# A change to a kernel

A Trainium2 kernel in raw Bass. Each change is traced through the code before it is run; then its result is given, and at the end why.

## The inputs

From the reference program:

~~~python
kernel_name = 'mk_conv_attn_hybrid_d2_conv_nhwc256_r2_672dbb'
~~~

The reference program's inputs, by name, type and shape:

~~~text
x: float32 [4, 32, 32, 128]
L0_conv_v_w: float32 [128, 256]
L0_conv_v_b: float32 [256]
L0_conv_qd_w: float32 [128, 144]
L0_conv_qd_b: float32 [144]
L0_conv_qs_w: float32 [128, 72]
L0_conv_qw_w: float32 [128, 72]
L0_conv_qw_b: float32 [72]
L0_conv_out_w: float32 [256, 128]
L0_conv_out_b: float32 [128]
L0_conv_prior: float32 [1, 1, 1, 1, 9, 2]
L0_conv_dscale: float32 [1, 1, 1, 8, 1, 1]
L1_attn_W_x: float32 [256, 128]
L1_attn_b_x: float32 [256]
L1_attn_W_slice: float32 [32, 32]
L1_attn_b_slice: float32 [32]
L1_attn_W_temp: float32 [1, 32]
L1_attn_b_temp: float32 [1]
L1_attn_W_out: float32 [128, 256]
L1_attn_b_out: float32 [128]
L1_ffn_Wr: float32 [128, 8]
L1_ffn_br: float32 [8]
L1_ffn_ln_g: float32 [8, 128]
L1_ffn_ln_b: float32 [8, 128]
L1_ffn_W1: float32 [8, 128, 512]
L1_ffn_b1: float32 [8, 512]
L1_ffn_W2: float32 [8, 512, 128]
L1_ffn_b2: float32 [8, 128]
~~~

## The kernel

This version passes the check below. Parts that the changes do not touch are left out, as marked.

~~~python
from contextlib import ExitStack
from collections import namedtuple
import concourse.bass as bass
from concourse import mybir
F32 = mybir.dt.float32
I32 = mybir.dt.int32
U32 = mybir.dt.uint32
ALU = mybir.AluOpType
ACT = mybir.ActivationFunctionType
AX = mybir.AxisListType.X
P = 128
B, HH, WW, C = 4, 32, 32, 128
N = HH * WW
NT = N // P
TILES = B * NT
G, GC, K = 8, 32, 9
NI, NU, NV = 2, 2, 3
NA = NU * NV
AK = NA * K
HALF_ROWS = 64
GRID = 32
NJ = 2
SETS = 86
SET_TILES = NI * NA
CHUNK_SETS = (18, 18, 18, 16, 16)
CHUNK = max(CHUNK_SETS)
CHUNK_FIRST = (0, 18, 36, 54, 70)
PARTS = 2
PAIRS = ((5, 4), (5, 4), (5, 4), (4, 4), (4, 4))
DEPTH = 4
AM = SETS // NJ * NV
KINDS = 2 + NU
IMAGES_GROUPS = B * G
COLS = 4 * G * K
QN = SET_TILES * G * K
COLUMN_STEPS = NT + (SET_TILES - NT) // 2
# ... lines 37 to 39 left out
HG, S, DH = 4, 32, 32
# ... lines 41 to 45 left out
TOP = 2
ROWS = TOP * NT + E - 1
TURNS = (ROWS + 3) // 4
CHUNKS = (0, 8, 16, ROWS)
RING = 4
GROUP_SLOTS = PARTS * len(CHUNK_SETS)
SLOTS = G * GROUP_SLOTS
LAST = IMAGES_GROUPS * GROUP_SLOTS
ALL_CHUNKS = LAST // PARTS
PREP_SLOTS = 22
# ... lines 56 to 65 stand in the diff
TURN_SLOT, JOIN_SLOT = 10, 12
PE_STEPS = {9: ("turn_tn",), 11: ("temps",), 16: ("logits0",), 17: ("logits1",), 18: ("logits2",), 19: ("logits3",),
# ... lines 68 to 91 stand in the diff
LATE_WIDE = 8
LATE_LOADS = {1: (4,), 2: (5,), 3: (6,), 4: (7, 8, 9, 10, 11), 7: (12, 13), **{i: (i + 6,) for i in range(8, ROWS - 6)}}
# ... lines 94 to 99 stand in the diff
conv_consts weights_turned ffn_turned turned_copied ln_cols_copied setup_done weights_joined joined_copied
biases_joined own_wait
x_transposed x_copied out_bias_added gn_chain channel_stats group_mean spread group_var group_std normalised
differenced columns_summed columns_biased values_copied sigmoid_done position_chain edges_taken edge_chain
# ... lines 104 to 110 stand in the diff
max_chain max_done exp_done norm_chain scale_done e_turned e_copied diagonal_made slice_sums sums_copied
eid_summed bdE_done M_summed M_copied
attn_out attn_added en_chain en_stats1 en_std1 en_stats2 en_std2 en_ready
# ... lines 114 to 120 stand in the diff
"""
# ... lines 122 to 127 stand in the diff
def prep_steps(table, slot):
    return [(b, step) for b in range(1, B) for when, step in table if PREP_SLOTS * (b - 1) + when == slot]
def turn_of(b, slot):
    slots = TURN_ROWS_SLOTS if b < B - 1 else LAST_TURN_SLOTS
    return [q for q in range(TURNS) if slots[q] == slot]
def tile_slots(b):
    return LATE_TILE_SLOTS if b == LATE else TILE_SLOTS
# ... lines 135 to 138 left out
def gelu_of(b, slot):
    slots = LATE_GELU_SLOTS if b == LATE else TILE_SLOTS
# ... lines 141 to 143 left out
def pick_slot(b):
    return LATE_PICK_SLOT if b == LATE else PICK_SLOT
def add_slot(b):
    return LATE_ADD_SLOT if b == LATE else ADD_SLOT
def works(b, slot):
    return [(image, at) for image, at in ((b - 2, slot + SLOTS), (b - 1, slot)) if image >= 0]
def tail_works(slot):
    return [(B - 1, slot + TAIL_FIRST), (LATE, slot + SLOTS)]
def last_of(table, slot):
    return [step for when, step in table if when < slot][-1:]
def share_of(slot, first, slots, count):
    at = slot - first
    return range(count * at // slots, count * (at + 1) // slots) if 0 <= at < slots else range(0)
def conv_attn_moe(nc, t_in, out):
    x_d = t_in["x"].rearrange("b h w c -> (b h w) c").rearrange("(b t p) c -> b p t c", t=NT, p=P)
    out_d = out.rearrange("b h w c -> (b h w) c").rearrange("(b t p) c -> b p t c", t=NT, p=P)
    with ExitStack() as ctx:
# ... lines 161 to 172 left out
        token_dram = nc.dram_tensor("token_rows", [TOP * N + ROWS * P, C], F32, kind="Internal").ap()
        values_dram = nc.dram_tensor("group_values", [B, G, N, GC], F32, kind="Internal").ap()
# ... lines 175 to 179 left out
        wv = sb("wv", [C, G * GC])
        qbias = sb("qbias", [P, COLS])
        vbias = sb("vbias", [P, G * GC])
        prior_b = sb("prior_b", [P, K, 2])
        dscale_b = sb("dscale_b", [P, G])
        outw = sb("outw", [P, G, C])
# ... lines 186 to 216 left out
        earlier = sb("earlier", [P, P])
# ... lines 218 to 222 left out
        ysb = sb("ysb", [P, DEPTH, CHUNK, NU, GRID])
# ... lines 224 to 228 left out
        at = [0]
# ... lines 230 to 261 left out
        at[0] = 0
        tn_tok = part(NT * C).rearrange("p (t c) -> p t c", t=NT)
        tnT = part(N)
# ... lines 265 to 275 left out
        at[0] = 0
# ... lines 277 to 285 left out
        at[0] = REGION - ROWS * C - ROWS * P - 2 * HID
# ... lines 287 to 308 left out
        def turned_rows(b, i):
            return xsT[:, i, :] if b < B - 1 else last_xsT[:, i, :]
# ... lines 311 to 343 left out
        scale_col = sb("scale_col", [P, 2, ROWS])
        shift_col = sb("shift_col", [P, 2, ROWS])
# ... lines 346 to 354 left out
        ps = ctx.enter_context(nc.psum_tensor("ps", [P, 8, 512], F32))
        def grid_of(bank):
            return ps[:, bank, 512 - GRID:512]
# ... lines 358 to 369 left out
        def hidden_bank(b, i):
            return LATE_HIDDEN_BANKS[i] if b == LATE else 6 if b < LATE else i % 4
        def expert_bank(b, i):
            return LATE_EXPERT_BANKS[i] if b == LATE else 7 if b < LATE else 4 + i % 2
# ... lines 374 to 377 left out
        def ring_part(b, i, w):
            if b == B - 1:
                return tail_ring[i % RING][:, w, :]
            if b == LATE and i >= LATE_WIDE:
# ... lines 382 to 384 left out
        def ring_done(b, i):
            if b == LATE and i >= LATE_WIDE:
# ... lines 387 to 390 left out
                return ring_loaded[r], LATE * len(range(r, ROWS, RING)) + LATE_WIDE // RING + use + 1
            return ring_loaded[i % RING], b * len(range(i % RING, ROWS, RING)) + i // RING + 1
        tiles_loaded = (s.tiles_loaded_0, s.tiles_loaded_1, s.tiles_loaded_2)
# ... lines 394 to 402 left out
        def rows_of(ig):
            return rowstage[:, ig, :, :] if ig < 2 else rw[:, ig % 2, :, :]
# ... lines 405 to 409 left out
        def chunk_of(ch):
            cc = ch % len(CHUNK_SETS)
            return ch // len(CHUNK_SETS), CHUNK_FIRST[cc], CHUNK_SETS[cc]
        def wait_taken(eng, slots):
            eng.wait_ge(s.a_taken, slots - LIFTED[slots])
            if LIFTED[slots]:
                eng.wait_ge(s.a_lifted, LIFTED[slots])
# ... lines 417 to 422 left out
        loads = {"conv": 0, "rest": 0}
        @block.sync
        def _(sp):
            def load(dst, src, which="rest"):
                loads[which] += 1
                sp.dma_start(dst, src).then_inc(s.weights_loaded if which == "rest" else s.conv_weights_loaded, 16)
            def bc(ap, n, rows=P):
                return ap.rearrange("(o n) -> o n", o=1).broadcast_to([rows, n])
            def load_conv_weights():
                nk = G * K
                load(wd_raw, t_in["L0_conv_qd_w"], "conv")
                load(wq[:, 2 * nk:3 * nk], t_in["L0_conv_qs_w"], "conv")
                load(wq[:, 3 * nk:4 * nk], t_in["L0_conv_qw_w"], "conv")
                load(wv[:, :], t_in["L0_conv_v_w"], "conv")
                load(bd_raw, bc(t_in["L0_conv_qd_b"], 2 * nk), "conv")
                load(prior_b[:, :, :].rearrange("p k d -> p (k d)"),
                     bc(t_in["L0_conv_prior"].rearrange("a b c d k x -> (a b c d k x)"), 2 * K), "conv")
# ... lines 440 to 451 stand in the diff
                    load(ws_raw[h * S:(h + 1) * S, :].rearrange("p (j d) -> p j d", j=HG),
                         t_in["L1_attn_W_slice"].rearrange("g (o d) -> g o d", o=1).broadcast_to([S, HG, DH]))
                load(lng, t_in["L1_ffn_ln_g"])
                load(lnb, t_in["L1_ffn_ln_b"])
                load(b1_raw, t_in["L1_ffn_b1"].rearrange("e (j p) -> (e j) p", p=P))
                load(boutb_b[:, :], bc(t_in["L1_attn_b_out"], C))
                load(bx_b[:, :], bc(t_in["L1_attn_b_x"], 256))
                with nc.allow_non_contiguous_dma(reason="bias columns of a few hundred numbers"):
                    load(bx_col[:, :], t_in["L1_attn_b_x"].rearrange("(h p) -> p h", p=P))
                    for h in range(HG):
                        load(bslice_raw[h * S:(h + 1) * S, :], t_in["L1_attn_b_slice"].rearrange("(p o) -> p o", o=1))
                        load(wt_col[h * S:(h + 1) * S, :], t_in["L1_attn_W_temp"].rearrange("o p -> p o"))
                load(btemp_col[:, :], bc(t_in["L1_attn_b_temp"], 1))
                load(wr[:, :], t_in["L1_ffn_Wr"])
                load(br_b[:, :], bc(t_in["L1_ffn_br"], E))
                for j in range(NT // 4):
                    load(b2[32 * j:32 * j + E, :], t_in["L1_ffn_b2"])
                sp.wait_ge(s.sort_consts, 5)
                sp.dma_start(sorted_dram.rearrange("(i p) c -> p i c", p=P),
                             zeros[:, 0:C].rearrange("p (o c) -> p o c", o=1).broadcast_to([P, ROWS, C]))\
                  .then_inc(s.rows_zeroed, 16)
                sp.dma_start(last_dram.rearrange("(i p) c -> p i c", p=P),
                             zeros[:, :].rearrange("p (o c) -> p o c", o=1).broadcast_to([P, ROWS, C + 1]))\
                  .then_inc(s.last_zeroed, 16)
            def store_values(b):
                sp.wait_ge(s.columns_biased, COLUMN_STEPS * b + 1)
                sp.wait_ge(s.values_copied, (NT - 1) * (b + 1))
                for g in range(G):
                    sp.dma_start(values_dram[b][g].rearrange("(t p) c -> p t c", p=P),
                                 v_sb[:, :, g * GC:(g + 1) * GC]).then_inc(s.values_stored, 16)
# ... lines 482 to 484 left out
            def load_rows_of(ig):
# ... lines 486 to 488 left out
                if ig >= 4:
                    sp.wait_ge(s.x_away, len(CHUNK_SETS) * (ig - 1))
                    sp.wait_ge(s.y_ready, NU * len(CHUNK_SETS) * (ig - 1))
# ... lines 492 to 494 left out
            def load_values(ig):
# ... lines 496 to 498 left out
                if ig >= 2:
                    sp.wait_ge(s.out_summed, ig - 1)
                for j in range(4):
                    sp.dma_start(vd[j * GRID:(j + 1) * GRID, ig % 2, :, :].rearrange("p x c -> p (x c)"),
                                 values_dram[b][g].rearrange("(y x) c -> y (x c)", x=GRID))\
                      .then_inc(values_loaded[ig % 2], 16)
            def store_image(b):
                sp.wait_ge(s.rows_added, TOP * NT * (b + 1))
                sp.dma_start(out_d[b], image(b)).then_inc(s.image_stored, 16)
            def load_choices():
                sp.wait_ge(s.rows_scattered, 16 * ROWS)
                sp.wait_ge(s.rows_added, TOP * NT * (B - 1))
                both = picked[:, :, :].rearrange("p (k t) c -> p k t c", k=TOP)
                rows = token_dram[0:TOP * N, :].rearrange("(k t p) c -> p k t c", k=TOP, p=P)
                for h in range(2):
                    half = slice(h * NT // 2, (h + 1) * NT // 2)
                    for c in range(TOP):
                        sp.dma_start(both[:, c, half, :], rows[:, c, half, :]).then_inc(choices_loaded[h], 16)
                for h in range(2):
                    half = slice(h * NT // 2, (h + 1) * NT // 2)
                    sp.wait_ge(s.rows_added, TOP * NT * (B - 1) + TOP * NT // 2 * (h + 1))
# ... lines 520 to 539 left out
            def load_experts():
                sp.wait_ge(s.out_summed, IMAGES_GROUPS)
                for e in range(E):
                    sp.dma_start(resident[:, e, 0, :], t_in["L1_ffn_W1"][e]).then_inc(s.experts_resident, 16)
# ... lines 544 to 546 left out
            def load_rows(b):
                sp.wait_ge(s.rows_sorted, 16 * TOP * NT * (b + 1))
# ... lines 549 to 555 left out
            def store_rows_out(b, q):
                sp.wait_ge(s.expert_copied, ROWS * b + CHUNKS[q + 1])
                if b:
                    sp.wait_ge(s.rows_picked, 16 * TOP * NT * b)
# ... lines 560 to 611 left out
        def _(pl):
# ... lines 613 to 632 left out
            pl.iota(grid_i, pattern=[[1, GRID]], base=0, channel_multiplier=0).then_inc(s.constants_made, 1)
# ... lines 634 to 636 left out
            for u in range(NU):
# ... lines 638 to 678 left out
            def number_tokens():
                pl.wait_ge(s.a_summed, LAST)
                pl.iota(counted, pattern=[[P, TOP * NT + ROWS]], base=1, channel_multiplier=1).then_inc(s.number_chain, 1)
# ... lines 682 to 684 left out
                pl.tensor_copy(last_xn[:, :, C], unowned[:, 0:TOP * NT]).then_inc(s.tokens_numbered, 1)
# ... lines 686 to 692 left out
            def pick_rows(b, m):
                if m == 0:
                    pl.wait_ge(s.expert_stored, 16 * 3 * (b + 1))
                    if b:
                        pl.wait_ge(s.rows_added, TOP * NT * b)
# ... lines 698 to 700 left out
            def side(b, slot):
                for b_, at in (works(b, slot) if b < B else tail_works(slot)):
                    for m in share_of(at, SORT_SLOT, SORT_SLOTS, TOP * NT):
                        sort_rows(b_, m)
                    if b_ == B - 1:
                        for i in tile_of(b_, at):
# ... lines 707 to 713 stand in the diff
                if first == 0:
                    wait_rows(pl, ig)
                if ch >= DEPTH:
                    pl.wait_ge(s.a_summed, PARTS * (ch - DEPTH + 1))
                pl.tensor_tensor(ysb[:, ch % DEPTH, 0:sets, NU - 1, :],
                                 rows_of(ig)[:, 1, first:first + sets].rearrange("p (s o) -> p s o", o=1)
                                 .broadcast_to([P, sets, GRID]),
                                 count[:, :].rearrange("p (o q) -> p o q", o=1).broadcast_to([P, sets, GRID]),
                                 ALU.subtract).then_inc(s.y_away, 1)
            def weigh(ch):
                ig, first, sets = chunk_of(ch)
                pl.wait_ge(s.y_within, ch + 1)
                for u in range(NU):
                    pl.tensor_tensor(ysb[:, ch % DEPTH, 0:sets, u, :], ysb[:, ch % DEPTH, 0:sets, NU - 1, :],
                                     rows_of(ig)[:, 2 + u, first:first + sets].rearrange("p (s o) -> p s o", o=1)
                                     .broadcast_to([P, sets, GRID]), ALU.mult).then_inc(s.y_ready, 1)
            pl.wait_ge(s.small_constants, 2)
            y_distances(0)
            y_distances(1)
            weigh(0)
            y_distances(2)
            weigh(1)
# ... lines 736 to 742 stand in the diff
                side(n // SLOTS, n % SLOTS)
            number_tokens()
            for slot in range(LAST_SLOT - TAIL_FIRST + 1):
                side(B, slot)
        @block.tensor
        def _(pe):
            later_steps = [later for slot in range(SLOTS) for later in prep_steps(PE_PREP, slot)]
            def prepare(b, step):
# ... lines 751 to 769 left out
                elif step < TURN:
                    c = step - COLUMN
# ... lines 772 to 783 left out
                    if c < NT:
# ... lines 785 to 787 left out
                        pe.matmul(ps[:, bank + 1, 0:G * GC], xdiff[:, c * P:(c + 1) * P], wv[:, :],
# ... lines 789 to 802 left out
            def query(bank, t):
                first = 256 * (t // NV) + t % NV
                return pe.matmul(ps[0:SETS, bank, 0:COLS],
                                 xwide[:, first:first + NV * SETS].rearrange("p (s r) -> p s r", r=NV)[:, :, 0],
# ... lines 807 to 833 left out
            def products(n):
# ... lines 835 to 838 left out
                for q in range(pairs):
                    for j in range(NJ):
                        col = (before + q) * NJ + j
                        for i in range(NI):
                            rows = slice(HALF_ROWS * i, HALF_ROWS * i + HALF_ROWS)
                            last = pe.matmul(ps[64 * j:64 * j + 64, bank + i, NV * GRID * q:NV * GRID * (q + 1)],
                                             ysb[rows, ch % DEPTH, col, :, :].rearrange("p u y -> p (u y)"),
                                             xsb[rows, ch % DEPTH, col, :, :].rearrange("p v x -> p (v x)"),
                                             start=True, stop=True,
                                             skip_group_check=True)
                last.then_inc(s.a_summed, 1)
            def contract(ig):
                pe.wait_ge(values_loaded[ig % 2], 16 * 4 * (ig // 2 + 1))
                wait_taken(pe, GROUP_SLOTS * (ig + 1))
                xs = GRID // 4
# ... lines 854 to 861 left out
                last.then_inc(s.out_summed, 1)
            def project(ig):
                pe.wait_ge(s.out_copied, 4 * (ig + 1))
                for t in range(NT):
                    last = pe.matmul(pcol(project_bank(ig), t), osp[:, ig % 2, t // 4, t // 2 % 2, t % 2 * P:(t % 2 + 1) * P],
                                     outw[:, ig % G, :], start=True, stop=True)
                    if ig == IMAGES_GROUPS - 1 and t == NT // 2 - 1:
                        last.then_inc(s.half_projected, 1)
                last.then_inc(s.projected, 1)
            def wait_for_prepared(b, step):
                if step == 0:
                    pe.wait_ge(s.x_copied, b + 1)
                elif step == 2:
                    pe.wait_ge(s.spread, b + 1)
                elif step == 3:
                    pe.wait_ge(s.group_std, b + 1)
                elif step < TURN:
                    c = step - COLUMN
                    pe.wait_ge(s.columns_biased, COLUMN_STEPS * b + c + 1)
# ... lines 881 to 884 left out
            def wait_for_step(b, step):
                if step == "turn_tn":
                    pe.wait_ge(s.tnT_copied, b + 1)
                elif step == "temps":
# ... lines 889 to 911 left out
            def wait_for_banks(b, slot):
                if b == 0:
                    for image_no in range(1, B):
                        for step in last_of(PE_PREP, slot - PREP_SLOTS * (image_no - 1)):
                            wait_for_prepared(image_no, step)
# ... lines 917 to 921 left out
                        pe.wait_ge(s.biases_joined, 1)
                    return
                if b == 1:
                    pe.wait_ge(s.rows_copied, TURN_STEPS * B)
                for image_no, at in works(b, slot):
                    for step in last_of([(when, step) for when in PE_STEPS for step in PE_STEPS[when]], at):
# ... lines 928 to 933 stand in the diff
            def attend(b, step):
                woven = b < B - 1
                if step == "turn_tn":
                    pe.wait_ge(s.tile_normalised, b + 1)
                    pe.wait_ge(s.joined_copied, 2)
# ... lines 939 to 945 left out
                elif step == "temps":
                    pe.wait_ge(s.tnT_copied, b + 1)
                    for i in range(4):
                        h, c = i // 2, i % 2
                        last = pe.matmul(ps[32 * i:32 * i + 32, bank_of(b, 3), :], wtc[:, h * DH:(h + 1) * DH],
                                         tnT[:, c * 512:(c + 1) * 512], start=True, stop=True)
                    last.then_inc(s.temps_summed, 1)
                elif step[:-1] == "logits":
# ... lines 954 to 961 left out
                    else:
                        pe.wait_ge(s.hidden_ready, ROWS * LATE + 3)
                        pe.wait_ge(s.expert_copied, ROWS * LATE + 1 + i)
                    bank = bank_of(b, 6 + i)
                    pe.matmul(ps[:, bank, :], wc[:, h * P:(h + 1) * P], tnT[:, c * 512:(c + 1) * 512],
# ... lines 967 to 1040 left out
                        last = pe.matmul(pcol(bank_of(b, 19), t), gateT[rows, h, :], b2[rows, :], start=True, stop=True)
                    last.then_inc(s.b2_summed, 1)
            def turn_rows(b, q):
                pe.wait_ge(tiles_loaded[q // 2], 16 * (b + 1))
                pe.wait_ge(s.b2_added, b + 1)
                if q == 0 and b == B - 1:
                    pe.wait_ge(s.hidden_ready, ROWS * b)
# ... lines 1048 to 1053 stand in the diff
            def hidden(b, i):
                if b < B - 1:
# ... lines 1056 to 1067 stand in the diff
                    last = pe.matmul(ps[:, hidden_bank(b, i), j * P:(j + 1) * P], ring_part(b, i, 0)[:, j * P:(j + 1) * P],
                                     turned_rows(b, i), start=True, stop=True)
                last.then_inc(s.hidden_summed, 1)
            def finish(b, i):
                pe.wait_ge(s.hidden_ready, ROWS * b + i + 1)
                if b < B - 1:
                    free = tiles_before(LATE_EXPERT_BANKS, i) if b == LATE else i
# ... lines 1075 to 1087 left out
            def work(b, slot):
                for step in PE_STEPS.get(slot, ()):
                    attend(b, step)
                for q in turn_of(b, slot):
# ... lines 1092 to 1094 left out
            def side(b, slot):
                if b == 0:
                    for image_no, step in prep_steps(PE_PREP, slot):
                        prepare(image_no, step)
# ... lines 1099 to 1102 left out
                for b_, at in (works(b, slot) if b < B else tail_works(slot)):
                    work(b_, at)
            pe.wait_ge(s.constants_made, 5)
            for _, step in PE_PREP:
                prepare(0, step)
            pe.wait_ge(s.constants_made, ALL_MADE)
            for n in range(LAST):
                ig, at = n // GROUP_SLOTS, n % GROUP_SLOTS
                b, g, slot, ch = ig // G, ig % G, n % SLOTS, n // PARTS
# ... lines 1112 to 1119 left out
                if n % PARTS == 0:
                    pe.wait_ge(s.x_ready, NV * (ch + 1))
                    pe.wait_ge(s.y_ready, NU * (ch + 1))
# ... lines 1123 to 1128 left out
                if ig and at == 1:
                    pe.wait_ge(s.out_copied, 4 * (ig - 1) + 2)
                elif ig and at == 2:
                    pe.wait_ge(s.out_copied, 4 * ig)
# ... lines 1133 to 1138 left out
            wait_for_banks(B - 1, SLOTS)
# ... lines 1140 to 1146 left out
        def _(act):
            act.wait_ge(s.small_constants, 1)
            def prepare(b, step):
# ... lines 1150 to 1152 left out
                elif step == 3:
                    act.wait_ge(s.group_var, b + 1)
                    act.activation(gn_std[:, :], ps[:, 7, 0:1], ACT.Sqrt, bias=eps_col[:, :]).then_inc(s.group_std, 1)
                elif step < COLUMN + NT:
# ... lines 1157 to 1159 left out
                    act.wait_ge(s.columns_summed, COLUMN_STEPS * b + c + 1)
# ... lines 1161 to 1167 left out
                elif step == SCALE:
                    act.wait_ge(s.columns_biased, COLUMN_STEPS * (b + 1))
                    scale = q_flat[:, 2 * QN:3 * QN]
                    act.activation(scale, scale, ACT.Sigmoid).then_inc(s.sigmoid_done, 1)
                else:
# ... lines 1173 to 1176 left out
                    if b == 1 and h == 0:
                        act.wait_ge(s.x_away, 2 * len(CHUNK_SETS))
                        act.wait_ge(s.y_ready, 2 * NU * len(CHUNK_SETS))
# ... lines 1180 to 1195 left out
            def x_edges(ch):
                act.wait_ge(s.x_away, ch + 1)
                away = xsb[:, ch % DEPTH, 0:chunk_of(ch)[2], NV - 1, :]
                act.activation(away, away, ACT.Relu, bias=1.0, scale=-1.0).then_inc(s.x_within, 1)
            def x_ramp(ch, v):
                act.wait_ge(s.x_within, ch + 1)
                sets = chunk_of(ch)[2]
                act.activation(xsb[:, ch % DEPTH, 0:sets, v, :], xsb[:, ch % DEPTH, 0:sets, NV - 1, :], ACT.Relu,
                               bias=pick[:, v:v + 1], scale=-1.0).then_inc(s.x_ready, 1)
            def spread_out(ig):
                act.wait_ge(s.out_summed, ig + 1)
                if ig >= 2:
                    act.wait_ge(s.projected, ig - 1)
                for m in range(4):
                    j, u = m // 2, m % 2
                    act.activation(osp[:, ig % 2, :, u, :].rearrange("p i (q r) -> p i q r", r=NA)
                                   [:, :, :, NV * j:NV * j + NV],
                                   ps[:, m, 0:NI * AM].rearrange("p (i q v) -> p i q v", i=NI, v=NV),
                                   ACT.Copy).then_inc(s.out_copied, 1)
            def lift(n):
                bank = PRODUCT_BANK[n % GROUP_SLOTS]
                first, m = first_column(n)
                act.wait_ge(s.a_summed, n + 1)
                act.activation(asb[:, :, :, first:first + m].rearrange("p x i m -> p i x m"),
                               ps[:, bank:bank + 2, 0:GRID * m].rearrange("p i (m x) -> p i x m", x=GRID),
                               ACT.Copy).then_inc(s.a_lifted, 1)
            def attend(b, step):
                if step == "std":
                    act.wait_ge(s.ln_stats, b + 1)
                    act.activation(f_sd[:, :], f_mv[:, :, 1], ACT.Sqrt, bias=eps_col[:, :]).then_inc(s.ln_std, 1)
                elif step == "tnT":
                    act.wait_ge(s.tn_turned, b + 1)
                    act.activation(tnT, two(bank_of(b, 0)), ACT.Copy).then_inc(s.tnT_copied, 1)
                elif step[:-1] == "logits":
# ... lines 1230 to 1234 left out
                    act.activation(own(b).eT[:, h, c * 512:(c + 1) * 512], ps[:, bank_of(b, 6 + i), :], ACT.Identity,
                                   bias=bslice_col[:, h:h + 1]).then_inc(s.logits_biased, 1)
                elif step == "warm":
                    act.activation(a_warm[:, :], eps_col[:, :], ACT.Exp)
                elif step in ("exp0", "exp1"):
                    soften(b, int(step[-1]))
                elif step in ("e0", "e1"):
# ... lines 1242 to 1250 left out
                elif step == "M":
                    act.wait_ge(s.M_summed, b + 1)
                    act.wait_ge(s.scale_done, b + 1)
                    for h in range(2):
                        act.activation(own(b).Msb[:, h, :], ps[:, bank_of(b, 13), h * P:(h + 1) * P], ACT.Copy,
                                       scale=a_sc[:, h:h + 1]).then_inc(s.M_copied, 1)
                elif step == "std1":
                    act.wait_ge(s.en_stats1, b + 1)
                    act.activation(f_sd[:, :], norms[:, :, 1], ACT.Sqrt, bias=eps_col[:, :]).then_inc(s.en_std1, 1)
                elif step == "std2":
                    act.wait_ge(s.en_stats2, b + 1)
                    act.activation(f_sd[:, :], norms[:, :, 3], ACT.Sqrt, bias=eps_col[:, :]).then_inc(s.en_std2, 1)
# ... lines 1263 to 1279 left out
            def soften(b, h):
                act.wait_ge(s.max_done, 2 * b + h + 1)
                act.activation(own(b).eT[:, h, :], own(b).eT[:, h, :], ACT.Exp, bias=a_nmax[:, h:h + 1],
                               accum_out=a_sum[:, h:h + 1]).then_inc(s.exp_done, 1)
            def gelu(b, i):
                act.wait_ge(s.hidden_summed, ROWS * b + i + 1)
                act.wait_ge(s.columns_ready, b + 1)
                if i >= 2:
                    act.wait_ge(s.expert_summed, ROWS * b + i - 1)
                for j in range(HJ):
# ... lines 1290 to 1298 stand in the diff
                if b == 0:
                    for image_no, step in prep_steps(ACT_PREP, slot):
                        prepare(image_no, step)
                    if slot == TURN_SLOT:
                        turn_weights()
                    if slot == JOIN_SLOT:
                        join_weights()
                for b_, at in (works(b, slot) if b < B else tail_works(slot)):
                    work(b_, at)
            for _, step in ACT_PREP:
# ... lines 1309 to 1316 left out
            for n in range(LAST):
                ch, part_no = n // PARTS, n % PARTS
                side(n // SLOTS, n % SLOTS)
                if ch + 2 < ALL_CHUNKS:
# ... lines 1321 to 1334 left out
        def _(dve):
# ... lines 1336 to 1338 left out
            def along(a, n):
                return a.rearrange("p (m o) -> p m o", o=1).broadcast_to([P, a.shape[1], n])
            def across(a, n):
                return a.rearrange("p (o m) -> p o m", o=1).broadcast_to([P, n, a.shape[1]])
            def small_constants():
# ... lines 1344 to 1346 left out
                for bank in sorted(set(PRODUCT_BANK)):
                    dve.tensor_copy(grid_of(bank), grid_i)
# ... lines 1349 to 1360 left out
                chain(s.small_constants, dve.tensor_tensor(lane[:, :], past[:, 0:NA - 2], past[:, 1:NA - 1],
                                                           ALU.subtract), 6)
                dve.tensor_tensor(pick[:, 1:2], lane[:, 0:1], lane[:, 3:4], ALU.add)
                dve.tensor_tensor(pick[:, 2:3], lane[:, 1:2], past[:, 4:5], ALU.add)
                dve.scalar_tensor_tensor(pick[:, 0:1], lane[:, 2:3], 1.0, past[:, 0:1], ALU.add, ALU.subtract)\
# ... lines 1366 to 1370 left out
            def conv_constants():
                nk = G * K
                dve.wait_ge(s.conv_weights_loaded, 16 * loads["conv"])
# ... lines 1374 to 1384 left out
            def prepare(b, step):
# ... lines 1386 to 1417 left out
                elif step == 16:
                    dve.tensor_tensor(image(b), image(b), outb_b[:, :].rearrange("p (o c) -> p o c", o=1)
                                      .broadcast_to([P, NT, C]), ALU.add).then_inc(s.out_bias_added, 1)
                elif step < COLUMN + COLUMN_STEPS:
# ... lines 1422 to 1427 left out
                    dve.wait_ge(s.columns_summed, COLUMN_STEPS * b + c + 1)
# ... lines 1429 to 1433 left out
                    if c == 0:
                        columns = dve.tensor_tensor(v_sb[:, c, :], ps[:, bank + 1, 0:G * GC], vbias[:, :], ALU.add)
# ... lines 1436 to 1445 left out
            def find_places(b, step):
                if step == SCALE:
# ... lines 1448 to 1450 left out
                    chain(s.position_chain, dve.scalar_tensor_tensor(
                        q2, q2, MAX_SCALE, sig.rearrange("p (o n) -> p o n", o=1).broadcast_to([SETS, 2, QN]),
                        ALU.mult, ALU.mult), 3 * b + 1)
                elif step == 21:
                    for d in range(2):
                        v = q_flat[:, d * QN:(d + 1) * QN].rearrange("p (g m) -> p g m", g=G)
                        last = dve.tensor_tensor(v, v, pos[0:SETS, d, :].rearrange("p (o m) -> p o m", o=1)
                                                 .broadcast_to([SETS, G, SET_TILES * K]), ALU.add)
# ... lines 1459 to 1468 left out
            def edge_weights(b, d):
# ... lines 1470 to 1474 left out
                for u in range(NU):
# ... lines 1476 to 1490 left out
            def x_distances(ch, grid):
                ig, first, sets = chunk_of(ch)
                if first == 0:
                    wait_rows(dve, ig)
                if ch >= DEPTH:
                    dve.wait_ge(s.a_summed, PARTS * (ch - DEPTH + 1))
                dve.tensor_tensor(xsb[:, ch % DEPTH, 0:sets, NV - 1, :],
                                  rows_of(ig)[:, 0, first:first + sets].rearrange("p (s o) -> p s o", o=1)
# ... lines 1499 to 1507 stand in the diff
                else:
                    dve.scalar_tensor_tensor(v, v, 0.0, units.rearrange("p (o q) -> p o q", o=1)
                                             .broadcast_to([P, sets, GRID]), ALU.max, ALU.min).then_inc(s.y_within, 1)
            def take(n):
                bank = PRODUCT_BANK[n % GROUP_SLOTS]
                first, m = first_column(n)
                dve.wait_ge(s.a_summed, n + 1)
                if n % GROUP_SLOTS == 0 and n:
                    dve.wait_ge(s.out_summed, n // GROUP_SLOTS)
                dve.tensor_copy(asb[:, :, :, first:first + m].rearrange("p x i m -> p i x m"),
                                ps[:, bank:bank + 2, 0:GRID * m].rearrange("p i (m x) -> p i x m", x=GRID))\
                   .then_inc(s.a_taken, 1)
# ... lines 1520 to 1541 left out
            def attend(b, step):
                img = image(b)
                one = lambda t: x_tok[:, b * NT + t, :]
                if step == "stats":
# ... lines 1546 to 1561 left out
                elif step == "normalise":
# ... lines 1563 to 1566 left out
                    for t in range(NT):
                        last = dve.tensor_scalar(tn_tok[:, t, :], one(t), f_mv[:, t, 0:1], f_r[:, t:t + 1],
                                                 ALU.subtract, ALU.mult)
                    last.then_inc(s.tile_normalised, 1)
                elif step == "bout":
                    dve.wait_ge(s.tile_normalised, b + 1)
                    dve.tensor_tensor(img, img, boutb_b[:, :].rearrange("p (o c) -> p o c", o=1)
                                      .broadcast_to([P, NT, C]), ALU.add).then_inc(s.bout_added, 1)
                elif step == "temps":
# ... lines 1576 to 1681 left out
            def find_gates(b):
                dve.wait_ge(s.exp_ready, b + 1)
                chain(s.gate_chain, dve.tensor_scalar(g_den[:, :], g_e[:, :], 1.0, None, ALU.add), 8 * b + 1)
                if b >= 2:
                    dve.wait_ge(s.rows_added, TOP * NT * (b - 1))
                chain(s.gate_chain, dve.reciprocal(g_w[:, b % 2, 0, :], g_den[:, :]), 8 * b + 2)
                chain(s.gate_chain, dve.tensor_tensor(g_w[:, b % 2, 1, :], g_w[:, b % 2, 0, :], g_e[:, :], ALU.mult), 8 * b + 3)
                for c in range(TOP):
# ... lines 1690 to 1703 left out
            def find_rows(b):
# ... lines 1705 to 1716 left out
                chain(s.rank_chain, dve.tensor_tensor(
                    row_marks, chosen[:, :, :, :],
                    row_base.rearrange("p (o t) e -> p o t e", o=1).broadcast_to([P, TOP, NT, E]),
# ... lines 1720 to 1722 left out
                if b >= 2:
                    dve.wait_ge(s.rows_picked, 16 * TOP * NT * (b - 1))
# ... lines 1725 to 1729 left out
            def find_columns(b, step):
                CC = 5
                if step == 0:
                    chain(s.own_chain, dve.tensor_tensor(owner, reached[:, :, 0:E], reached[:, :, 1:E + 1],
                                                         ALU.subtract), CC * b + 1)
# ... lines 1735 to 1737 left out
                    dve.tensor_reduce(scale_col[:, b % 2, :], one, AX, ALU.add)
# ... lines 1739 to 1741 left out
                    chain(s.own_chain, dve.tensor_reduce(shift_col[:, b % 2, :], two_, AX, ALU.add), CC * b + 4)
# ... lines 1743 to 1745 left out
                                                 across(b1_turned[:, :].rearrange("p (e j) -> p e j", j=HJ)[:, :, j],
                                                        ROWS), ALU.mult)
                    chain(s.own_chain, last, CC * b + 5)
                else:
                    dve.tensor_reduce(b1_col[:, b % 2, :, :].rearrange("p i j -> p (i j)"), owner_col
                                      .rearrange("p i j e -> p (i j) e"), AX, ALU.add).then_inc(s.columns_ready, 1)
            def scale_rows(b, q):
# ... lines 1753 to 1759 stand in the diff
            def find_homes(q):
                tiles = slice(CHUNKS[q], CHUNKS[q + 1])
                number = last_rows[:, tiles, C]
                dve.wait_ge(tiles_loaded[q], 16 * B)
                dve.wait_ge(s.tokens_numbered, 1)
                chain(s.place_chain, dve.scalar_tensor_tensor(
                    place_f[:, tiles], number, 0.0, unowned[:, TOP * NT:TOP * NT + ROWS][:, tiles],
                    ALU.is_equal, ALU.mult), q + 1)
                dve.scalar_tensor_tensor(place_no[:, tiles], number, -1.0, place_f[:, tiles], ALU.add, ALU.add)\
# ... lines 1769 to 1772 left out
            def copy_weights(i):
# ... lines 1774 to 1776 left out
                if i < RING:
                    dve.wait_ge(s.expert_summed, ROWS * LATE + LATE_WIDE + 2 * RING + i + 1)
# ... lines 1779 to 1783 left out
            def add_rows(b, m):
                if b < B - 1:
                    c, t = m // NT, m % NT
                    first = TOP * NT * b + t + 1
                else:
                    half, c, t = m // NT, m // (NT // 2) % TOP, m // NT * (NT // 2) + m % (NT // 2)
                    first = TOP * NT * b + TOP * NT // 2 * half + t % (NT // 2) + 1
                if b == B - 1:
                    if m % NT == 0:
                        dve.wait_ge(choices_loaded[half], 16 * TOP)
                elif m == 0:
                    dve.wait_ge(s.rows_picked, 16 * TOP * NT * (b + 1))
                if m == 0:
                    dve.wait_ge(s.b2_added, b + 1)
                if c:
                    dve.wait_ge(s.rows_added, first)
# ... lines 1800 to 1802 left out
            def work(b, slot):
                for step in (DVE_STEPS if b < B - 1 else DVE_LAST).get(slot, ()):
                    attend(b, step)
                for q in turn_of(b, slot):
                    scale_rows(b, q)
                for i in tile_of(b, slot):
                    if b == B - 1 and i in CHUNKS[0:3]:
                        find_homes(CHUNKS.index(i))
                    if i:
                        copy_rows(b, i - 1)
                        if b == LATE and 0 <= i - LATE_WIDE - 2 * RING - 2 < RING:
# ... lines 1814 to 1816 left out
                for m in share_of(slot, add_slot(b), ADD_SLOTS, TOP * NT):
                    add_rows(b, m)
            def side(b, slot):
                if b == 0:
                    for image_no, step in prep_steps(DVE_PREP, slot):
                        prepare(image_no, step)
# ... lines 1823 to 1826 left out
                for b_, at in (works(b, slot) if b < B else tail_works(slot)):
                    work(b_, at)
            small_constants()
            for _, step in DVE_PREP:
# ... lines 1831 to 1839 left out
            for n in range(LAST):
                ig, at, ch = n // GROUP_SLOTS, n % GROUP_SLOTS, n // PARTS
                side(ig // G, n % SLOTS)
                if at == 0 and ig >= 2 and (ig - 1) % G:
                    conv_add(ig - 2)
                elif at == 2 and ig and ig % G == 0:
                    conv_add(ig - 1)
                if n % PARTS == 0 and ch + 2 < ALL_CHUNKS:
                    dve.wait_ge(s.a_summed, n + 1)
# ... lines 1849 to 1854 stand in the diff
            conv_add(IMAGES_GROUPS - 2)
            dve.wait_ge(s.conv_added, IMAGES_GROUPS - 1)
            for slot in range(LAST_SLOT - TAIL_FIRST + 1):
                side(B, slot)
def kernel(**inputs):
# ... lines 1860 to 1874 left out
~~~

## The check

Each version is built for the chip and then run in the instruction-level simulator with its race detector on. The run must end, and the outputs must be finite and agree with the reference within bounds. A version can fail by a data race, a semaphore race, a deadlock, NaN or inf, wrong values, a read of memory that it has not written, or a refusal by the build. The simulator fills memory that was never written with NaN and refuses most reads of bytes that still belong to an earlier tile.

## Change 1, to the kernel above

~~~diff
--- before.py
+++ after.py
@@ -56,10 +56,10 @@
 COLUMN_SLOTS = tuple(range(13, 13 + COLUMN_STEPS))
 COLUMN, TURN, SCALE = 4, 30, 40
 TURN_PREP = tuple((31 + h, TURN + h) for h in range(TURN_STEPS))
-PE_PREP = ((0, 0), (5, 2), (8, 3)) + tuple((COLUMN_SLOTS[c], COLUMN + c) for c in range(COLUMN_STEPS)) + TURN_PREP
-ACT_PREP = (((0, 0), (8, 3)) + tuple((COLUMN_SLOTS[c], COLUMN + c) for c in range(1, NT))
+PE_PREP = ((2, 0), (6, 2), (8, 3)) + tuple((COLUMN_SLOTS[c], COLUMN + c) for c in range(COLUMN_STEPS)) + TURN_PREP
+ACT_PREP = (((2, 0), (8, 3)) + tuple((COLUMN_SLOTS[c], COLUMN + c) for c in range(1, NT))
             + ((23, SCALE), (27, 27)) + TURN_PREP)
-DVE_PREP = (((1, 1), (5, 2), (9, 3), (10, 20), (11, 15))
+DVE_PREP = (((3, 1), (6, 2), (9, 3), (10, 20), (11, 15))
             + tuple((COLUMN_SLOTS[c], COLUMN + c) for c in range(COLUMN_STEPS))
             + ((24, SCALE), (25, 21), (26, 22), (27, 16), (28, 19), (29, 23)))
 SP_PREP = ((23, 11), (35, 12))
@@ -68,24 +68,24 @@
             21: ("turn_e0",), 23: ("turn_e1",), 25: ("sums",), 26: ("eid",), 27: ("M",), 28: ("out",),
             35: ("turn_xt",), 36: ("router",),
             43: ("ranks",), 44: ("turn_gate",), 45: ("b2",)}
-ACT_STEPS = {5: ("std",), 9: ("tnT",), 16: ("logits0",), 17: ("logits1",), 18: ("logits2",), 19: ("logits3", "exp0"),
+ACT_STEPS = {7: ("std",), 9: ("tnT",), 16: ("logits0",), 17: ("logits1",), 18: ("logits2",), 19: ("logits3", "exp0"),
              21: ("e0", "exp1"), 23: ("e1",), 25: ("sums",), 27: ("M",),
              31: ("std1",), 35: ("xt",), 36: ("std2",), 38: ("exp",), 42: ("xn",), 44: ("gateT",)}
-DVE_STEPS = {3: ("stats",), 6: ("normalise",), 8: ("bout",), 11: ("temps",), 12: ("recip0",), 14: ("recip1",),
+DVE_STEPS = {3: ("stats",), 7: ("normalise",), 8: ("bout",), 11: ("temps",), 12: ("recip0",), 14: ("recip1",),
              16: ("logits0",), 17: ("logits1", "max0"), 18: ("logits2",), 19: ("logits3", "max1"),
              23: ("diagonal",), 25: ("norms",), 26: ("bdE",), 28: ("add",), 29: ("stats1",),
              32: ("normalise1",), 34: ("stats2",), 36: ("top",), 38: ("normalise2",), 40: ("gates",), 43: ("rows",),
              44: ("columns0",), 45: ("b2",), 46: ("columns1",), 47: ("columns2",)}
-ACT_LAST = {**ACT_STEPS, 15: ("warm",), 20: ("exp1",), 19: ("logits3", "exp0"), 21: ("e0",)}
-DVE_LAST = {**DVE_STEPS, 12: ("recip0", "recip1"), 14: (), 38: (), 41: ("normalise2",)}
+ACT_LAST = {**ACT_STEPS, 5: ("std",), 7: (), 15: ("warm",), 20: ("exp1",), 19: ("logits3", "exp0"), 21: ("e0",)}
+DVE_LAST = {**DVE_STEPS, 6: ("normalise",), 7: (), 12: ("recip0", "recip1"), 14: (), 38: (), 41: ("normalise2",)}
 WEIGHT_SLOT = 45
 SORT_SLOT, SORT_SLOTS = 44, 12
 ROW_SLOT = 56
 TURN_ROWS_SLOTS = (61, 61, 62, 62, 63, 63)
 LAST_TURN_SLOTS = (61, 62, 65, 69, 73, 77)
 TILE_SLOTS = tuple(range(64, 88))
-PICK_SLOT, PICK_SLOTS = 89, 12
-ADD_SLOT, ADD_SLOTS = 101, 5
+PICK_SLOT, PICK_SLOTS = 89, 24
+ADD_SLOT, ADD_SLOTS = 113, 5
 LAST_SLOT = ADD_SLOT + ADD_SLOTS
 TAIL_FIRST = 3
 LATE = B - 2
@@ -94,6 +94,7 @@
 LATE_TILE_SLOTS = tuple(SLOTS + at for at in (2, 9, 10, 11, 16, 26, 29, 33) + tuple(range(40, 40 + ROWS + 1 - 8)))
 LATE_GELU_SLOTS = tuple(SLOTS + at for at in (2, 9, 10, 11, 23, 26, 29, 35) + tuple(range(40, 40 + ROWS + 1 - 8)))
 LATE_PICK_SLOT, LATE_ADD_SLOT, LATE_LAST_SLOT = SLOTS + 58, SLOTS + 74, SLOTS + 84
+LATE_PICK_SLOTS = 12
 assert len(TILE_SLOTS) == ROWS + 1 and len(TURN_ROWS_SLOTS) == TURNS
 EVENTS = """
 constants_made small_constants conv_weights_loaded weights_loaded x_first_loaded x_rest_loaded
@@ -104,7 +105,7 @@
 weights_ready
 rows_turned rows_copied values_stored rows_stored
 rows_even rows_odd values_even values_odd
-x_away x_within x_ready y_away y_within y_ready a_summed a_taken a_lifted out_summed out_copied
+x_away x_within x_ready y_apart y_away y_within y_ready a_summed a_taken a_lifted out_summed out_copied
 projected half_projected half_added conv_added
 ln_chain ln_stats ln_std ln_recip tile_normalised tn_turned tnT_copied
 temps_summed scale_chain rtemp_ready bout_added logits_summed logits_biased logits_done
@@ -114,7 +115,7 @@
 xn_ready xt_turned xt_copied router_summed router_chain exp_ready gate_chain gate_done gate_turned
 gateT_copied b2_summed b2_added
 sort_consts rows_zeroed own_chain ranks_summed rank_chain slots_ready tiles_ready columns_ready rows_sorted
-tiles_loaded_0 tiles_loaded_1 tiles_loaded_2 tiles_turned tiles_scaled
+tiles_loaded_0 tiles_loaded_1 tiles_loaded_2 tiles_turned tiles_scaled even_scaled
 ring_0 ring_1 ring_2 ring_3 wide_0 wide_1 wide_2 wide_3 experts_resident tail_weights_copied
 hidden_summed hidden_ready expert_summed expert_copied expert_stored rows_picked rows_added image_stored
 number_chain tokens_numbered place_chain places_found last_zeroed xn_copied rows_scattered choices_loaded_0 choices_loaded_1
@@ -122,6 +123,11 @@
 def lifted(n):
     slot = n % SLOTS
     return slot % 2 == 1 and (n < SLOTS or 8 < slot < 56)
+def apart(ch):
+    return ch >= 3 and 44 <= 2 * (ch - 3) % SLOTS < 58
+APART = [0]
+for _ch in range(ALL_CHUNKS):
+    APART.append(APART[-1] + apart(_ch))
 LIFTED = [0]
 for _n in range(LAST):
     LIFTED.append(LIFTED[-1] + lifted(_n))
@@ -440,12 +446,11 @@
                 load(dscale_b[:, :], bc(t_in["L0_conv_dscale"].rearrange("a b c g k x -> (a b c g k x)"), G), "conv")
                 load(qbias[:, 3 * nk:4 * nk], bc(t_in["L0_conv_qw_b"], nk), "conv")
                 load(outb_b[:, :], bc(t_in["L0_conv_out_b"], C), "conv")
-                for j in range(4):
-                    load(outw[j * GC:(j + 1) * GC, :, :],
-                         t_in["L0_conv_out_w"].rearrange("(g c) o -> c g o", g=G), "conv")
                 sp.wait_ge(s.constants_made, EARLY_CLEAR)
                 load(vbias[0:1, :], bc(t_in["L0_conv_v_b"], G * GC, 1), "conv")
             def load_other_weights():
+                for j in range(4):
+                    load(outw[j * GC:(j + 1) * GC, :, :], t_in["L0_conv_out_w"].rearrange("(g c) o -> c g o", g=G))
                 load(wx_raw, t_in["L1_attn_W_x"].rearrange("(h p) c -> p h c", p=P))
                 load(wout_raw, t_in["L1_attn_W_out"])
                 for h in range(HG):
@@ -707,7 +712,7 @@
                             if i:
                                 scatter_rows(i - 1)
                     else:
-                        for m in share_of(at, pick_slot(b_), PICK_SLOTS, TOP * NT):
+                        for m in share_of(at, pick_slot(b_), PICK_SLOTS if b_ < LATE else LATE_PICK_SLOTS, TOP * NT):
                             pick_rows(b_, m)
             def y_distances(ch):
                 ig, first, sets = chunk_of(ch)
@@ -736,7 +741,7 @@
             for n in range(LAST):
                 ch, part_no = n // PARTS, n % PARTS
                 if part_no == 0:
-                    if ch + 3 < ALL_CHUNKS:
+                    if ch + 3 < ALL_CHUNKS and not apart(ch + 3):
                         y_distances(ch + 3)
                     if ch + 2 < ALL_CHUNKS:
                         weigh(ch + 2)
@@ -928,6 +933,7 @@
                         wait_for_step(image_no, step)
                     for q in last_of([(TURN_ROWS_SLOTS[q], q) for q in range(TURNS)], at):
                         pe.wait_ge(s.tiles_scaled, TURNS * image_no + q + 1)
+                        pe.wait_ge(s.even_scaled, TURNS * image_no + q + 1)
                     for i in last_of([(tile_slots(image_no)[i], i) for i in range(ROWS + 1)], at):
                         pe.wait_ge(s.hidden_ready, ROWS * image_no + min(i + 1, ROWS))
                         pe.wait_ge(s.expert_copied, ROWS * image_no + i)
@@ -1048,6 +1054,7 @@
                     pe.wait_ge(s.expert_copied, ROWS * b)
                 elif q >= 2:
                     pe.wait_ge(s.tiles_scaled, TURNS * b + q - 1)
+                    pe.wait_ge(s.even_scaled, TURNS * b + q - 1)
                 for i in range(4 * q, min(4 * q + 4, ROWS)):
                     last = pe.transpose(ps[:, 6 + q % 2, i % 4 * P:(i % 4 + 1) * P], rows_of_tile(b, i), ident[:, :])
                 last.then_inc(s.tiles_turned, 1)
@@ -1056,12 +1063,14 @@
                     loaded, fills = ring_done(b, i)
                     pe.wait_ge(loaded, 32 * fills)
                     pe.wait_ge(s.tiles_scaled, TURNS * (b + 1))
+                    pe.wait_ge(s.even_scaled, TURNS * (b + 1))
                     free = tiles_before(LATE_HIDDEN_BANKS, i) if b == LATE else i
                     if free:
                         pe.wait_ge(s.hidden_ready, ROWS * b + free)
                 else:
                     pe.wait_ge(s.tail_weights_copied, i + 1)
                     pe.wait_ge(s.tiles_scaled, TURNS * b + i // 4 + 1)
+                    pe.wait_ge(s.even_scaled, TURNS * b + i // 4 + 1)
                     if i >= 4:
                         pe.wait_ge(s.hidden_ready, ROWS * b + i - 3)
                 for j in range(HJ):
@@ -1290,9 +1299,19 @@
                     last = act.activation(hT[:, i % 2, j, :], ps[:, hidden_bank(b, i), j * P:(j + 1) * P], ACT.Gelu,
                                           bias=b1_col[:, b % 2, i, j:j + 1])
                 last.then_inc(s.hidden_ready, 1)
+            def scale_rows(b, q):
+                if q == 0:
+                    act.wait_ge(s.columns_ready, b + 1)
+                act.wait_ge(s.tiles_turned, TURNS * b + q + 1)
+                for i in range(4 * q, min(4 * q + 4, ROWS), 2):
+                    last = act.activation(turned_rows(b, i), ps[:, 6 + q % 2, i % 4 * P:(i % 4 + 1) * P], ACT.Identity,
+                                          bias=shift_col[:, b % 2, i:i + 1], scale=scale_col[:, b % 2, i:i + 1])
+                last.then_inc(s.even_scaled, 1)
             def work(b, slot):
                 for step in (ACT_STEPS if b < B - 1 else ACT_LAST).get(slot, ()):
                     attend(b, step)
+                for q in turn_of(b, slot):
+                    scale_rows(b, q)
                 for i in gelu_of(b, slot):
                     gelu(b, i)
             def side(b, slot):
@@ -1499,9 +1518,19 @@
                                   .broadcast_to([P, sets, GRID]),
                                   grid.rearrange("p (o q) -> p o q", o=1).broadcast_to([P, sets, GRID]),
                                   ALU.subtract).then_inc(s.x_away, 1)
+            def y_distances(ch, grid):
+                ig, first, sets = chunk_of(ch)
+                dve.tensor_tensor(ysb[:, ch % DEPTH, 0:sets, NU - 1, :],
+                                  rows_of(ig)[:, 1, first:first + sets].rearrange("p (s o) -> p s o", o=1)
+                                  .broadcast_to([P, sets, GRID]),
+                                  grid.rearrange("p (o q) -> p o q", o=1).broadcast_to([P, sets, GRID]),
+                                  ALU.subtract).then_inc(s.y_apart, 1)
             def y_ramp(ch, units=None):
                 sets = chunk_of(ch)[2]
-                dve.wait_ge(s.y_away, ch + 1)
+                if ch + 1 > APART[ch + 1]:
+                    dve.wait_ge(s.y_away, ch + 1 - APART[ch + 1])
+                if APART[ch + 1]:
+                    dve.wait_ge(s.y_apart, APART[ch + 1])
                 v = ysb[:, ch % DEPTH, 0:sets, NU - 1, :]
                 if units is None:
                     dve.tensor_scalar(v, v, 0.0, 1.0, ALU.max, ALU.min).then_inc(s.y_within, 1)
@@ -1753,7 +1782,7 @@
                 if q == 0:
                     dve.wait_ge(s.columns_ready, b + 1)
                 dve.wait_ge(s.tiles_turned, TURNS * b + q + 1)
-                for i in range(4 * q, min(4 * q + 4, ROWS)):
+                for i in range(4 * q + 1, min(4 * q + 4, ROWS), 2):
                     last = dve.tensor_scalar(turned_rows(b, i), ps[:, 6 + q % 2, i % 4 * P:(i % 4 + 1) * P],
                                              scale_col[:, b % 2, i:i + 1], shift_col[:, b % 2, i:i + 1], ALU.mult, ALU.add)
                 last.then_inc(s.tiles_scaled, 1)
@@ -1849,6 +1878,8 @@
                     bank = PRODUCT_BANK[at]
                     if ch + 3 < ALL_CHUNKS:
                         x_distances(ch + 3, grid_of(bank))
+                        if apart(ch + 3):
+                            y_distances(ch + 3, grid_of(bank))
                     y_ramp(ch + 2, units_of(bank))
                 if not lifted(n):
                     take(n)
~~~

### Trace

1. The diff, in order.
- PREP tables: steps 0, 1 and 2 move to slots 2, 3 and 6 (from 0, 1 and 5).
- ACT_STEPS and DVE_STEPS: "std" and "normalise" both move to slot 7. ACT_LAST and DVE_LAST restore 5 and 6.
- PICK_SLOTS 12→24 and ADD_SLOT 101→113. LATE_PICK_SLOTS = 12 is new.
- `apart`, `APART` and the new semaphores y_apart and even_scaled.
- The four `outw` loads move from the "conv" count to the "rest" count.
- Pool: a different share count for picking, and `y_distances` skipped for apart chunks.
- PE: even_scaled waits in four functions.
- ACT: new `scale_rows` on even tiles, reading banks 6 and 7.
- DVE: new `y_distances` into ysb, split waits in `y_ramp`, and `scale_rows` on odd tiles.

2. Constants. GROUP_SLOTS = 2·5 = 10, SLOTS = 80, LAST = 320, ALL_CHUNKS = 160. TILE_SLOTS has 24 entries, so ROWS = 23 and TURNS = 26//4 = 6.

3. Which chunks are apart? `2 * (ch - 3) % SLOTS` is (2(ch−3)) mod 80. The range 44..57 gives ch mod 40 = 25..31, seven chunks per image. Chunk c+3 is issued at n = 2c, so the slot used is the issuing slot. APART has 161 entries and its highest index used is 160.

4. y_away and y_apart counts. For ch = 24, APART[25] = 0 and the wait is y_away ≥ 25. For ch = 25, the waits are y_away ≥ 25 and y_apart ≥ 1. For ch = 32, APART[33] = 7 and y_away ≥ 26, which the 26th Pool distance meets: chunks 0..24 and then 32. At ch = 159, APART[160] = 28 and y_away ≥ 132 = 160−28. Each semaphore has one incrementing engine, in order. DVE issues distance 25 at n = 44 and ramps it at n = 46, so its own wait is never ahead of its own increment.

5. Is the new DVE write of ysb ordered after the old readers? It follows `x_distances(ch + 3, ...)`, which waits `a_summed` ≥ PARTS·(ch−DEPTH+1) for the same slot. At ch = 25 that is 2·22 = 44, both products of chunk 21. PE had waited y_ready for chunk 21, so Pool's `weigh(21)` is behind it too. The write is ordered.

6. Skipped Pool waits. Chunks 25 and 30 have first == 0, so `wait_rows(pl, ig)` vanishes for groups 5 and 6. `weigh(25)` reads `rows_of(5)[:, 2 + u]`. It waits `y_within` ≥ 26. DVE increments that in y_ramp(25), after its own wait_rows(dve, 5) in x_distances(25). Chunk 32 is Pool's next distance. It is issued at ch = 29, after weigh(30) at ch = 28, which carries wait_rows(dve, 6) in the same way. `load_rows_of` guards overwriting by x_away and y_ready; y_ready comes after y_apart through y_within.

7. Operands of DVE `y_distances`: in0 is SBUF rows, in1 is `grid_of(bank)` in PSUM, and the output is SBUF fp32. Only one tensor comes from PSUM, so it is legal. Can PE write that bank meanwhile? DVE waited `a_summed` ≥ n+1, and n is even. `lifted` needs an odd slot, so take(n) follows on DVE, and PE reuses the pair only through the taken counts, as the ramp's `units_of(bank)` already requires. ACT's lifts take odd n.

8. outw. `project(0)` reads outw, and its visible wait is only out_copied. The "rest" loads now carry outw. The SP function adds to `loads["rest"]` as it is traced, so a later `loads["rest"]` wait grows with it. PE turns the rest weights at slot 10 and joins them at 12, while the first projection needs contract(0), which needs all ten takes of group 0. The exact project(0) slot and the weights_loaded wait are in left-out lines. The printed `conv_add(ig - 2)` at ig = 2 leaves slots 11 to 20 for it, after TURN_SLOT's place. No printed line shows a hole.

9. PREP moves. PE step 0 at 2, ACT at 2, DVE step 1 at 3, PE and DVE step 2 at 6, PE and ACT step 3 at 8, DVE step 3 at 9. Producers are not later than consumers. The PE wait on the last step with `when < slot` moves along: x_copied from slot 3, spread from slot 7. For image 2 step 0 is at 24, past image 1's last column at 22 (13+10−1). It formerly shared slot 22, so overlap shrinks. DVE step 2 for image 2 lands at 28, beside step 19, and uses other counters as far as printed.

10. Attention moves. DVE normalise in slot 7 follows stats at 3. ACT "std" in slot 7 waits ln_stats and needs nothing of DVE's slot 7. turn_tn at 9 waits tile_normalised. No cycle appears.

11. Picking. Slots 89..112, adding 113..117, LAST_SLOT = 118. For images 0 and 1, works reaches slot 159, so both finish. An add at 113 is the next image's slot 33, and the next sort starts at its 44 (124). `find_gates` for b = 2 waits rows_added of image 0, added 87 slots before. SP's placement of store_image is left out and cannot be judged. Tail: image 3 runs to slot 118, LATE's work is long done, and all five engines loop to the same LAST_SLOT.

12. Scaling split. q = 0: ACT 0,2 and DVE 1,3. q = 5: ACT 20,22 and DVE 21. Every tile is written once and `last` is always set. Each engine increments once per q, 6 per image. PE turn q ≥ 2 waits both at 6b+q−1, the q−2 reader of its bank. `hidden` waits both at 6(b+1), or at 6b+i//4+1 in the last image. Bank 6 or 7 reuse by hidden is therefore guarded.

13. Does ACT see scale_col and shift_col? `columns_ready` ≥ b+1 is incremented by DVE after both reduces and the chain. Are they overwritten by image b+2? DVE's copies wait on expert sums, which follow PE's even_scaled wait. xsT's old readers are PE matmuls of the previous image, ahead of tiles_turned, since matmuls complete in order. In the last image, at q = 0 PE waits hidden_ready ROWS·b and expert_copied ROWS·b first, ordering LATE's ACT and DVE work. Scale and bias are fp32 [P,1] operands, legal for Identity.

14. ACT and DVE both read bank 6+q%2 after the same tiles_turned, at disjoint columns, with no order between them. The Trainium skill's PSUM page says that two engines on one bank × quadrant collide on the chip, reads against reads included. Is this a data race here? Nothing is written during either read. The PE writes before and after are ordered by tiles_turned and both scaled counts. The simulated detector flagging a read pair is not established by any printed line, so this stays the open risk.

15. Could ACT's scaling deadlock? At slot 61 ACT waits for PE's turn in that slot's work. PE's turn 0 waits tiles loaded and b2_added from slot 45. Turn 2 at 62 needs both scalings of turn 0, issued at 61. PE's products need x_ready for chunks ACT prepared two chunks ahead. The order is the same as gelu's, and it closes.

16. Weighing. Counts, reuse and operand rules close. The riskiest new access is ACT reading even tiles of bank 6 or 7 beside DVE. PE is closed off from it by `pe.wait_ge(s.even_scaled, TURNS * b + q - 1)`, and only the read-against-read sharing remains. The forecast is a pass, with a bank conflict as the main alternative and the unseen SP order after it.

Verdict before the run: it passes the check (chance of passing: 68 in 100).

### Result

The version failed with a data race.

~~~text
PsumBankConflict: PSUM bank conflict (core 0): Activation READ(ps) and the earlier DVE READ(ps) both use PSUM bank 6, partitions 0-31, and nothing orders them: the earlier instruction is DVE instruction #582 and engine Activation is only synchronized with DVE instructions through #577.
Prior Instruction I-20352 : DVE TensorScalarPtr out=[dt.float32@region_set+5152:[[11680, 128], [1, 128]]] in=[dt.float32@ps_set+3456:[[4096, 128], [1, 128]], dt.float32@scale_col_set+3:[[46, 128], [1, 1]], dt.float32@shift_col_set+3:[[46, 128], [1, 1]]] op0=AluOpType.mult reverse0=False op1=AluOpType.add reverse1=False apply_transpose=False is_tensor_scalar_addr=False is_scalar_tensor_tensor=False is_tensor_tensor_scan=False negate_second_output=False  update:S[tiles_scaled]++1
Current Instruction I-17425 : ACT Activation wait:S[tiles_turned]>=1 out=[dt.float32@region_set+4768:[[11680, 128], [1, 128]]] in=[dt.float32@ps_set+3072:[[4096, 128], [1, 128]], dt.float32@shift_col_set:[[46, 128], [1, 1]], dt.float32@scale_col_set:[[46, 128], [1, 1]], 0] func=ActivationFunctionType.Identity 
~~~

## Trying a fix

Step 14 found this. ACT reads offset 3072 (tile 0), DVE 3456 (tile 3, #582), both bank 6, b = 0, q = 0; ACT knows DVE only through #577. ACT must wait for that turn's `tiles_scaled`; DVE needs nothing from ACT's scaling of that turn.

~~~diff
--- before.py
+++ after.py
@@ -1304,4 +1304,5 @@
                     act.wait_ge(s.columns_ready, b + 1)
                 act.wait_ge(s.tiles_turned, TURNS * b + q + 1)
+                act.wait_ge(s.tiles_scaled, TURNS * b + q + 1)
                 for i in range(4 * q, min(4 * q + 4, ROWS), 2):
                     last = act.activation(turned_rows(b, i), ps[:, 6 + q % 2, i % 4 * P:(i % 4 + 1) * P], ACT.Identity,
~~~

The count TURNS * b + q + 1 is reached by DVE's last read of that turn, so ACT's reads follow it. DVE's next read of the bank follows PE's turn q + 2, which waits for `even_scaled`. DVE's scaling waits only for PE, so no cycle shows, also at slots 65 to 77. Later DVE increments follow the counted ones. The main risks are an unseen DVE wait on ACT and the moved `outw` loads. Chance of passing: 80 in 100.

The patched version passed the check.

The pass confirms that ordering the two readers of a bank is enough; the patched version was not run on a chip. The patch cures the fault but gives up the overlap of the two engines within a turn. Against "ACT must wait", DVE waiting for ACT would order them too. Against "waits only for PE", DVE also has `dve.wait_ge(s.columns_ready, b + 1)` at q = 0, a count that DVE itself raises. "PE's turn q + 2" exists only for q up to 3; after turns 4 and 5 the `even_scaled` waits in `hidden` or, for image `LATE`, in `wait_for_banks` hold PE back.

## Why change 1 failed

The rule is in the Trainium skill's PSUM page: accesses by two engines to one bank × quadrant collide when they overlap in time, reads against reads and disjoint columns included. Before the change DVE alone scaled every tile, so no such pair existed. A chip would be harmed when the reads overlap: the page measures `PSUM_COLLISION` and mostly wrong data in colliding reads. This kernel on a chip: not run.

The trace in hindsight. Step 14 found the exact pair, then asked whether it was a data race and leaned on "Nothing is written during either read". That applied the ordinary memory rule to PSUM, although the page it cited counts reads against reads. At b = 0 and q = 0 both engines wait for `tiles_turned` of 1 and read bank 6, so the conflict could be settled before the run. Step 16 kept it as the main alternative but still forecast a pass.

Step 12 rightly closed PE against both readers, but never asked whether the readers were closed against each other. The patched version adds that one order and leaves PE's waits as they were.

Step 8 is false where it says that contract(0) needs "all ten takes of group 0". By `slot % 2 == 1 and (n < SLOTS or 8 < slot < 56)`, ACT lifts the five odd slots of group 0, which leaves five takes and five lifts. Step 1 miscounts the functions with new PE waits: the diff adds four `even_scaled` waits in three functions (`wait_for_banks`, `turn_rows` and twice in `hidden`). Step 11's "87 slots before" counts from the first add, at slot 113. The wait in `find_gates` needs all 16 adds of image 0, and the last is at slot 117, which is 83 slots before. None of these slips touches this failure.

To carry over. When a change splits the evacuation of a PSUM bank between VectorE and ScalarE, check that something orders the two engines' accesses per bank × quadrant, even if both only read and their columns are disjoint. A wait between the two readers cures it; splitting the work by bank avoids the pair.
